# A change to a kernel

A Trainium2 kernel in Tile for eight cores. Each change is traced through the code before it is run; then its result is given, and at the end why.

## The inputs

From the reference program:

~~~python
kernel_name = 'mk_sandwich_d1_jaxref_r4_ddfb4d'
~~~

The reference program's inputs, by name, type and shape, before any split over the cores:

~~~text
L0_attn_hidden_states: bfloat16 [16, 512, 256]
L0_attn_ln_gamma: bfloat16 [256]
L0_attn_ln_beta: bfloat16 [256]
L0_attn_W_qkv: bfloat16 [768, 256]
L0_attn_b_qkv: bfloat16 [768]
L0_attn_W_out: bfloat16 [256, 256]
L0_attn_b_out: bfloat16 [256]
L0_ffn_router_kernel_DE: bfloat16 [256, 8]
L0_ffn_kernel_gating_EDF: bfloat16 [8, 256, 512]
L0_ffn_kernel_up_EDF: bfloat16 [8, 256, 512]
L0_ffn_kernel_down_EFD: bfloat16 [8, 512, 256]
~~~

## The kernel

This version passes the check below.

~~~python
from contextlib import ExitStack
import concourse.bass as bass
from concourse import mybir
from concourse.masks import make_identity, make_upper_triangular
F = mybir.ActivationFunctionType
A = mybir.AluOpType
BF = mybir.dt.bfloat16
F32 = mybir.dt.float32
I32 = mybir.dt.int32
X = mybir.AxisListType.X
ET = mybir.EngineType
PSUM = bass.MemoryType.PSUM
CAP = 128
SLOTS = 8 * CAP
EPS = 1e-5
WARM = 10
QKV = 12
SAFE = 310.0
def input_shard_spec():
    return {"L0_attn_hidden_states": (("core_a", "core_b", "hbm"), None, None)}
def rsqrt(nc, pool, v, n, name):
    y = pool.tile([128, n], F32, name=name + "_y")
    t = pool.tile([128, n], F32, name=name + "_t")
    nc.vector.tensor_scalar(y[:].bitcast(I32), v.bitcast(I32), -0.5, float(0x5F3759DF), A.mult, A.add)
    for _ in range(2):
        nc.vector.tensor_tensor(t[:], y[:], y[:], A.mult)
        nc.vector.scalar_tensor_tensor(t[:], t[:], -0.5, v, A.mult, A.mult)
        nc.vector.scalar_tensor_tensor(y[:], t[:], 1.5, y[:], A.add, A.mult)
    return y
U = "step of a chain on one engine"
def wait(n, brief=()):
    for _ in range(n):
        yield
        if brief and brief[0]:
            return
def weave(streams):
    left = [[iter(s), n, 0] for s, n in streams]
    while left:
        one = min(left, key=lambda z: (z[2] + 1) / z[1])
        try:
            next(one[0])
            one[2] += 1
        except StopIteration:
            left.remove(one)
def kernel(tc, ins, outs):
    nc = tc.nc
    x_in = ins["L0_attn_hidden_states"]
    out = outs[0]
    with ExitStack() as es:
        cst = es.enter_context(tc.tile_pool(name="cst", bufs=1))
        wk = es.enter_context(tc.tile_pool(name="wk", bufs=2))
        pp = es.enter_context(tc.tile_pool(name="pp", bufs=1, space=PSUM))
        def ps(tag, bufs, shape, dt=F32):
            return pp.tile(shape, dt, tag=tag, bufs=bufs, name=tag)
        def rot(shape, dt=F32):
            n = 1
            for k in shape[1:]:
                n *= k
            w = 1024 if dt == F32 else 2048
            whole = ps("s", 3, [128, w], dt)
            t = whole[:, 0:n]
            if len(shape) == 3:
                t = t.rearrange("p (a b) -> p a b", a=shape[1])
            elif len(shape) == 4:
                t = t.rearrange("p (a b c) -> p a b c", a=shape[1], b=shape[2])
            return t
        sbig = rot
        ctp = lambda shape, dt=F32: ps("ct", 1, shape, dt)
        yp = lambda shape, dt=F32: ps("y", 1, shape, dt)
        start = ExitStack()
        start.enter_context(tc.manual_schedule(engines={ET.PE, ET.Activation, ET.DVE}))
        x = cst.tile([128, 8, 256], BF, name="x")
        xf = x_in.rearrange("b s h -> (b s) h").rearrange("(i p j) h -> p i j h", p=128, j=2)
        wq = cst.tile([128, 6, 256], BF, name="wq")
        wqv = ins["L0_attn_W_qkv"].rearrange("(t p) h -> p t h", p=128)
        nc.sync.dma_start(out=x[:, 0:4, :].rearrange("p (i j) h -> p i j h", j=2), in_=xf[:, 0:2])
        nc.scalar.dma_start(out=wq[:], in_=wqv)
        nc.sync.dma_start(out=x[:, 4:8, :].rearrange("p (i j) h -> p i j h", j=2), in_=xf[:, 2:4])
        idb = cst.tile([128, 128], BF, name="idb")
        make_identity(nc, idb[:])
        io = cst.tile([128, 1], I32, name="io")
        nc.gpsimd.iota(io[:], pattern=[[0, 1]], base=0, channel_multiplier=1)
        idf = cst.tile([128, 128], F32, name="idf")
        make_identity(nc, idf[:])
        ones = cst.tile([1, 128], BF, name="ones")
        nc.gpsimd.memset(ones[:], 1.0)
        gb = cst.tile([128, 2, 2], BF, name="gb")
        bqp = cst.tile([128, 8], BF, name="bqp")
        bv = cst.tile([128, 2], BF, name="bv")
        rt = cst.tile([128, 2, 8], BF, name="rt")
        bo = cst.tile([1, 256], BF, name="bo")
        nc.vector.memset(bqp[:], 0.0)
        bqv = ins["L0_attn_b_qkv"]
        with nc.allow_non_contiguous_dma(reason="small vectors"):
            nc.scalar.dma_start(out=gb[:, 0, :], in_=ins["L0_attn_ln_gamma"].rearrange("(c p) -> p c", p=128))
            nc.scalar.dma_start(out=gb[:, 1, :], in_=ins["L0_attn_ln_beta"].rearrange("(c p) -> p c", p=128))
            for g in range(4):
                nc.sync.dma_start(
                    out=bqp[32 * g : 32 * g + 16, :],
                    in_=bqv[0:512].rearrange("(t g d) -> g d t", g=4, d=16)[g],
                )
            nc.gpsimd.dma_start(out=bv[:], in_=bqv[512:768].rearrange("(c p) -> p c", p=128))
            nc.gpsimd.dma_start(out=rt[:], in_=ins["L0_ffn_router_kernel_DE"].rearrange("(c p) e -> p c e", p=128))
        nc.gpsimd.dma_start(out=bo[:], in_=ins["L0_attn_b_out"][None, :])
        wo = cst.tile([128, 2, 256], BF, name="wo")
        nc.sync.dma_start(out=wo[:], in_=ins["L0_attn_W_out"].rearrange("(t p) h -> p t h", p=128))
        wg = cst.tile([128, 8, 2, 512], BF, name="wg")
        wu = cst.tile([128, 8, 2, 512], BF, name="wu")
        wd = cst.tile([128, 8, 4, 256], BF, name="wd")
        for e in range(8):
            nc.sync.dma_start(out=wg[:, e], in_=ins["L0_ffn_kernel_gating_EDF"][e].rearrange("(c p) f -> p c f", p=128))
            nc.sync.dma_start(out=wu[:, e], in_=ins["L0_ffn_kernel_up_EDF"][e].rearrange("(c p) f -> p c f", p=128))
            nc.sync.dma_start(out=wd[:, e], in_=ins["L0_ffn_kernel_down_EFD"][e].rearrange("(c p) f -> p c f", p=128))
        io2 = cst.tile([128, 1], I32, name="io2")
        nc.vector.tensor_single_scalar(io2[:], io[:], 31, A.bitwise_and)
        bko = cst.tile([128, 1], F32, name="bko")
        nc.vector.tensor_scalar(bko[:], io2[:], 16.0, None, A.is_equal)
        grp = cst.tile([128, 1], I32, name="grp")
        nc.vector.tensor_single_scalar(grp[:], io[:], 5, A.arith_shift_right)
        low = cst.tile([128, 1], F32, name="low")
        nc.vector.tensor_scalar(low[:], io2[:], 16.0, None, A.is_lt)
        sel = cst.tile([128, 32], BF, name="sel")
        nc.vector.memset(sel[:], 0.0)
        for g in range(4):
            nc.vector.tensor_scalar(sel[:, g : g + 1], grp[:], float(g), low[:, 0:1], A.is_equal, A.mult)
        zero = cst.tile([128, 256], BF, name="zero")
        nc.gpsimd.memset(zero[:], 0.0)
        upper = cst.tile([128, 128], BF, name="upper")
        make_upper_triangular(nc, upper[:], 1.0, diag=False)
        onesq = cst.tile([128, 128], BF, name="onesq")
        nc.gpsimd.memset(onesq[:], 1.0)
        iot8 = cst.tile([128, 8], F32, name="iot8")
        nc.gpsimd.iota(iot8[:], pattern=[[1, 8]], base=0, channel_multiplier=0, allow_small_or_imprecise_dtypes=True)
        iotm = cst.tile([128, 128], BF, name="iotm")
        nc.gpsimd.iota(iotm[:], pattern=[[1, 128]], base=-256, channel_multiplier=0, allow_small_or_imprecise_dtypes=True)
        ebase = cst.tile([128, 2, 8], BF, name="ebase")
        for q in range(2):
            nc.gpsimd.tensor_scalar_mul(ebase[:, q, :], iot8[:], CAP / 128)
        inb = cst.tile([128, 4], F32, name="inb")
        for g in range(4):
            nc.vector.tensor_scalar(inb[:, g : g + 1], grp[:], float(g), None, A.is_equal)
        gbf = cst.tile([128, 2, 2], F32, name="gbf")
        nc.gpsimd.tensor_copy(gbf[:], gb[:])
        bqf = cst.tile([128, 8], F32, name="bqf")
        nc.gpsimd.tensor_copy(bqf[:], bqp[:])
        rtf = cst.tile([128, 2, 8], F32, name="rtf")
        nc.gpsimd.tensor_copy(rtf[:], rt[:])
        nc.gpsimd.tensor_scalar(bqf[:, 4:8], bqf[:, 4:8], bko[:, 0:1], None, A.add)
        wT = cst.tile([128, 2, 8, 4, 32], BF, name="wT")
        nc.vector.memset(wT[:, :, :, :, 16:32], 0.0)
        wvT = cst.tile([128, 2, 256], BF, name="wvT")
        woT = cst.tile([128, 2, 256], BF, name="woT")
        QM = [cst.tile([128, 4, 4, 512], BF, name=f"QM{b}") for b in range(2)]
        KT = cst.tile([128, 4, 1024], BF, name="KT")
        va = cst.tile([128, 8, 16, 32], BF, name="va")
        nc.gpsimd.memset(va[:, :, :, 17:32], 0.0)
        nc.gpsimd.memset(va[:, :, :, 16:17], 1.0)
        for c in range(2):
            p = sbig([128, 6, 128], BF)
            for o in range(6):
                nc.tensor.transpose(p[:, o, :], wq[:, o, 128 * c : 128 * c + 128], idb[:])
            nc.scalar.activation(
                wT[:, c, :, :, 0:16],
                p[:, 0:4, :].rearrange("p o (t g s) -> p (o t) g s", g=4, s=16),
                F.Copy,
            )
            nc.scalar.activation(wvT[:, c, :].rearrange("p (o s) -> p o s", o=2), p[:, 4:6, :], F.Copy)
        warm = ctp([128, 512])
        for _ in range(WARM):
            nc.tensor.matmul(warm[:], wT[:, 0, 0].rearrange("p g s -> p (g s)"), wT[:, 0, 0:4].rearrange("p t g s -> p (t g s)"), start=True, stop=True)
        st = cst.tile([128, 8, 6], F32, name="st")
        mv = cst.tile([128, 8, 2], F32, name="mv")
        xn = cst.tile([128, 8, 256], BF, name="xn")
        xa = cst.tile([128, 8, 256], F32, name="xa")
        xnT = cst.tile([128, 2, 1024], BF, name="xnT")
        btot = cst.tile([128, 256], F32, name="btot")
        flags = cst.tile([1, 8], I32, name="flags")
        xs = [nc.dram_tensor(f"xs{i}", [SLOTS, 256], BF).ap() for i in range(4)]
        yd = [nc.dram_tensor(f"yd{i}", [SLOTS, 256], BF).ap() for i in range(3)]
        for i in range(4):
            nc.sync.dma_start(
                out=xs[i].rearrange("(s p) d -> p s d", p=128), in_=zero[:].unsqueeze(1).to_broadcast([128, SLOTS // 128, 256])
            )
        nrs = cst.tile([128, 8], F32, name="nrs")
        def ln1(b):
            t0 = 4 * b
            for t in range(t0, t0 + 4):
                nc.vector.bn_stats(st[:, t, :], x[:, t, :])
            for t in range(t0, t0 + 4):
                nc.vector.bn_aggr(mv[:, t, :], st[:, t, :])
            ve = cst.tile([128, 4], F32, name=f"ve{b}")
            nc.vector.tensor_scalar(ve[:], mv[:, t0 : t0 + 4, 1], 1.0 + EPS, EPS * EPS, A.mult, A.add)
            r12 = rsqrt(nc, cst, ve[:], 4, f"r12{b}")
            for i in range(4):
                t = t0 + i
                nc.vector.tensor_scalar(xn[:, t, :], x[:, t, :], mv[:, t, 0:1], r12[:, i : i + 1], A.subtract, A.mult)
        def xa_of(b):
            v1 = cst.tile([128, 4], F32, name=f"v1{b}")
            nc.vector.tensor_scalar_add(v1[:], mv[:, 4 * b : 4 * b + 4, 1], EPS)
            r1 = rsqrt(nc, cst, v1[:], 4, f"r1{b}")
            for i in range(4):
                t = 4 * b + i
                nc.gpsimd.tensor_scalar(xa[:, t, :], x[:, t, :], mv[:, t, 0:1], r1[:, i : i + 1], A.subtract, A.mult)
                nc.gpsimd.tensor_tensor(xa[:, t, :], xa[:, t, :], btot[:], A.add)
        def qkv(b):
            sl = slice(512 * b, 512 * b + 512)
            for c in range(2):
                p = rot([128, 512], BF)
                for t in range(4):
                    nc.tensor.transpose(p[:, 128 * t : 128 * t + 128], xn[:, 4 * b + t, 128 * c : 128 * c + 128], idb[:])
                nc.scalar.activation(
                    xnT[:, c, sl], p[:], F.Identity, bias=gbf[:, 1, c : c + 1], scale=gbf[:, 0, c : c + 1]
                )
            yield
            mm = wk.tile([128, 2], F32, name="mm")
            late = []
            now_ = 512 if b else 256
            qs = wk.tile([128, 2, SLOTS], BF, name="xT", bufs=2)[:].rearrange("p c (t q) -> p (c t) q", t=2)
            for k in range(2):
                nqk = yp([128, 512])
                for t in range(4):
                    p = rot([128, 512])
                    for c in range(2):
                        nc.tensor.matmul(
                            p[:], wT[:, c, 4 * k + t].rearrange("p g s -> p (g s)"), xnT[:, c, sl], start=(c == 0), stop=(c == 1)
                        )
                    if len(late) == 2:
                        late.pop(0)()
                    sq = wk.tile([128, 512], BF, name=("sq", "qt")[t % 2])
                    bias = bqf[:, 4 * k + t : 4 * k + t + 1]
                    if k == 0:
                        nc.scalar.activation(qs[:, t, :], p[:], F.Identity, bias=bias)
                        for g in range(4):
                            nc.vector.tensor_scalar_mul(QM[b][:, t, g, 0:now_], qs[:, t, 0:now_], inb[:, g : g + 1])
                        (nc.vector, nc.gpsimd)[b == 0].tensor_tensor(sq[:], qs[:, t, :], qs[:, t, :], A.mult)
                    else:
                        nc.vector.tensor_scalar_add(KT[:, t, sl], p[:], bias)
                        nc.scalar.activation(sq[:], p[:], F.Square, bias=bias)
                    def norm(t=t, k=k, sq=sq, nqk=nqk):
                        nc.tensor.matmul(nqk[32 * t : 32 * t + 32, :], sel[:], sq[:], start=True, stop=True, tile_position=(0, 32 * t))
                        if t == 3:
                            nc.vector.tensor_reduce(mm[:, k : k + 1], nqk[:], X, A.max)
                    late.append(norm)
                    yield
            for kp in range(2):
                p = rot([128, 2, 256])
                for j in range(2):
                    kt = 2 * kp + j
                    for c in range(2):
                        nc.tensor.matmul(
                            p[:, j, :], xnT[:, c, 512 * b + 128 * kt : 512 * b + 128 * kt + 128], wvT[:, c, :],
                            start=(c == 0), stop=(c == 1), skip_group_check=True,
                        )
                if late:
                    late.pop(0)()
                nc.scalar.activation(
                    va[:, 4 * b + 2 * kp : 4 * b + 2 * kp + 2, :, 0:16], p[:].rearrange("p j (h d) -> p j h d", d=16), F.Copy
                )
                yield
            nc.vector.tensor_tensor(mm[:, 0:1], mm[:, 0:1], mm[:, 1:2], A.mult)
            pm = rot([128, 128])
            nc.tensor.transpose(pm[0:1, :], mm[:, 0:1], idf[:])
            m1 = wk.tile([1, 1], F32, name="m1")
            nc.vector.tensor_reduce(m1[:], pm[0:1, :], X, A.max)
            nc.vector.tensor_scalar(flags[:, b : b + 1], m1[:], SAFE * SAFE, None, A.is_gt)
            yield
            if b == 0:
                for t in range(4):
                    for g in range(4):
                        nc.vector.tensor_scalar_mul(QM[b][:, t, g, 256:512], qs[:, t, 256:512], inb[:, g : g + 1])
        def guard(b):
            sl = slice(512 * b, 512 * b + 512)
            unsafe = nc.values_load(flags[0:1, b : b + 1], engines=[ET.PE, ET.DVE, ET.Activation, ET.Pool, ET.SP], min_val=0, max_val=1)
            with tc.If(unsafe > 0):
                nm = wk.tile([128, 4, 128], BF, name="nm", bufs=1)
                nc.vector.memset(nm[:], 0.0)
                with tc.For_i(0, 4) as t, tc.For_i(0, 512, 128) as q0:
                    kt = KT[:, bass.ds(t, 1), sl].rearrange("p a k -> p (a k)")
                    for h in range(2):
                        p = rot([128, 2, 512])
                        for g in range(2):
                            qm = QM[b][:, bass.ds(t, 1), 2 * h + g, bass.ds(q0, 128)].rearrange("p a q -> p (a q)")
                            nc.tensor.matmul(p[:, g, :], qm, kt, start=True, stop=True)
                        cols = nm[:].rearrange("p g s -> p (g s)")[:, 320 * h + 16 : 320 * h + 177 : 160]
                        nc.vector.tensor_reduce(cols, p[:], X, A.max, negate=True)
                    pt = rot([128, 4, 128], BF)
                    for g in range(4):
                        nc.tensor.transpose(pt[:, g, :], nm[:, g, :], idb[:])
                    qm = QM[b][:, bass.ds(t, 1), :, bass.ds(q0, 128)].rearrange("p a g q -> p (a g) q")
                    nc.vector.tensor_tensor(qm, qm, pt[:], A.add)
        x1 = xa
        res = xn
        st8 = {}
        blocks = [(0, 0), (0, 256), (1, 0), (1, 256)]
        def ptile():
            return wk.tile([128, 1024], BF, name="pt", bufs=6)
        def tiles(i):
            b, q0 = blocks[i]
            return slice(4 * b + q0 // 128, 4 * b + q0 // 128 + 2)
        def attn(i):
            (b, q0), nq = blocks[i], 256
            kk = 256 // nq
            hh = 512 // nq
            cts = wk.tile([128, 4, 256], BF, name="cts", bufs=1)[:, :, 0:nq]
            pend = []
            ct = None
            def av(t):
                for kc in range(4):
                    for g in range(4):
                        nc.tensor.matmul(
                            ct[32 * g : 32 * g + 32, t % 2, :],
                            va[:, 4 * b + kc, 4 * t + g, :],
                            pend[kc // kk][:, kc % kk, g, :],
                            start=(kc == 0 and t % 2 == 0),
                            stop=(kc == 3),
                            skip_group_check=True,
                            tile_position=(0, 32 * g),
                        )
                del pend[: 4 // kk]
                if t % 2 == 1:
                    nc.vector.tensor_copy(cts[:, t - 1 : t + 1, :], ct[:])
            for t in range(4):
                for kp in range(4 // kk):
                    s = sbig([128, kk, 4, nq])
                    for kc in range(kk):
                        k0 = 512 * b + 128 * (kp * kk + kc)
                        for h in range(4 // hh):
                            r = slice(hh * h, hh * h + hh)
                            nc.tensor.matmul(
                                s[:, kc, r, :], KT[:, t, k0 : k0 + 128], QM[b][:, t, r, q0 : q0 + nq], start=True, stop=True
                            )
                    pt = ptile()[:].rearrange("p (k g q) -> p k g q", k=kk, g=4)
                    nc.scalar.activation(pt, s, F.Exp, scale=0.25)
                    pend.append(pt)
                    if kp == (1 if kk == 1 else 0) and t > 0:
                        if t % 2 == 1:
                            ct = ctp([128, 2, nq])
                        av(t - 1)
                    yield
            av(3)
            st8[i] = cts
        def rsqrt_g(v, n, name):
            y = wk.tile([128, n], F32, name=name + "_y")
            t = wk.tile([128, n], F32, name=name + "_t")
            nc.vector.tensor_scalar(y[:].bitcast(I32), v.bitcast(I32), -0.5, float(0x5F3759DF), A.mult, A.add)
            yield U
            for _ in range(2):
                nc.vector.tensor_tensor(t[:], y[:], y[:], A.mult)
                yield U
                nc.vector.scalar_tensor_tensor(t[:], t[:], -0.5, v, A.mult, A.mult)
                yield U
                nc.vector.scalar_tensor_tensor(y[:], t[:], 1.5, y[:], A.add, A.mult)
                yield U
            return y
        def stats(src, nm, nt):
            m = wk.tile([128, 2, 2], F32, name=nm + "m")
            s6 = wk.tile([128, 2, 6], F32, name=nm + "s")
            for q in range(nt):
                nc.vector.bn_stats(s6[:, q, :], src[:, q, :])
            yield U
            for q in range(nt):
                nc.vector.bn_aggr(m[:, q, :], s6[:, q, :])
            v = wk.tile([128, nt], F32, name=nm + f"v{nt}")
            yield U
            nc.vector.tensor_scalar_add(v[:], m[:, 0:nt, 1], EPS)
            yield U
            r = yield from rsqrt_g(v[:], nt, nm + f"r{nt}")
            return m, r
        def post(i):
            nq, nt, tl = 256, 2, tiles(i)
            cts = st8.pop(i)
            ctx = wk.tile([128, 2, 16, 16], BF, name="ctx", bufs=1)[:, 0:nt]
            p = rot([128, nt, 16, 32], BF)
            for q in range(nt):
                for t in range(4):
                    nc.tensor.transpose(
                        p[:, q, 4 * t : 4 * t + 4, :].rearrange("p h d -> p (h d)"), cts[:, t, 128 * q : 128 * q + 128], idb[:]
                    )
            rc = wk.tile([128, 2, 16], F32, name="rc", bufs=1)[:, 0:nt]
            nc.vector.reciprocal(rc, p[:, :, :, 16])
            yield U
            nc.vector.tensor_tensor(ctx, p[:, :, :, 0:16], rc.unsqueeze(3).to_broadcast([128, nt, 16, 16]), A.mult)
            yield from wait(2, past)
            p = rot([128, 2, nt, 128], BF)
            for c in range(2):
                for q in range(nt):
                    nc.tensor.transpose(p[:, c, q, :], ctx[:, q, 8 * c : 8 * c + 8, :].rearrange("p h d -> p (h d)"), idb[:])
            cT = wk.tile([128, 2, 2, 128], BF, name="cT", bufs=1)[:, :, 0:nt]
            nc.vector.tensor_copy(cT, p)
            yield from wait(2, past)
            po = rot([128, nt, 256])
            for q in range(nt):
                for c in range(2):
                    nc.tensor.matmul(po[:, q, :], cT[:, c, q, :], woT[:, c, :], start=(c == 0), stop=(c == 1), skip_group_check=True)
            tt_ = wk.tile([128, 2, 256], F32, name="tt_", bufs=1)[:, 0:nt]
            x1b = x1[:, tl, :]
            nc.vector.tensor_tensor(tt_, po, x1b, A.add)
            yield
            m, r = yield from stats(tt_, "la", nt)
            for q in range(nt):
                nc.vector.tensor_scalar(tt_[:, q, :], tt_[:, q, :], m[:, q, 0:1], r[:, q : q + 1], A.subtract, A.mult)
            yield U
            nc.vector.tensor_tensor(x1b, tt_, x[:, tl, :], A.add)
            yield U
            m, r = yield from stats(x1b, "lb", nt)
            xb = gr[i]["xb"][:]
            for q in range(nt):
                nc.gpsimd.tensor_scalar(xb[:, q, :], x1b[:, q, :], m[:, q, 0:1], r[:, q : q + 1], A.subtract, A.mult)
            yield from wait(5, past)
            p = rot([128, 2, nq])
            for q in range(nt):
                for c in range(2):
                    nc.tensor.transpose(p[:, c, 128 * q : 128 * q + 128], x1b[:, q, 128 * c : 128 * c + 128], idf[:])
            xTf = wk.tile([128, 2, 256], F32, name="xTf", bufs=1)[:, :, 0:nq]
            nc.vector.tensor_copy(xTf, p)
            yield from wait(2, past)
            pl = rot([128, nt, 8])
            for q in range(nt):
                for c in range(2):
                    nc.tensor.matmul(
                        pl[:, q, :], xTf[:, c, 128 * q : 128 * q + 128], rtf[:, c, :], start=(c == 0), stop=(c == 1), skip_group_check=True
                    )
            lg = wk.tile([128, 2, 8], F32, name="lg")[:, 0:nt]
            m8 = wk.tile([128, 2, 8], F32, name="m8")[:, 0:nt]
            mi = wk.tile([128, 2, 8], mybir.dt.uint32, name="mi")[:, 0:nt]
            for q in range(nt):
                nc.vector.scalar_tensor_tensor(lg[:, q, :], nrs[:], m[:, q, 0:1], pl[:, q, :], A.mult, A.add)
            yield U
            for q in range(nt):
                nc.vector.max(m8[:, q, :], lg[:, q, :])
            yield U
            for q in range(nt):
                nc.vector.max_index(mi[:, q, :], m8[:, q, :], lg[:, q, :])
            yield U
            o12 = gr[i]["o12"][:]
            for k in range(2):
                nc.vector.tensor_tensor(
                    o12[:, k], iot8[:].unsqueeze(1).to_broadcast([128, nt, 8]), mi[:, :, k : k + 1].to_broadcast([128, nt, 8]), A.is_equal
                )
            yield U
            yield from route(i, o12)
            ng = wk.tile([128, 2, 9], F32, name="ng", bufs=1)[:, 0:nt]
            nc.vector.tensor_tensor(ng[:, :, 0:8], lg, m8[:, :, 0:1].to_broadcast([128, nt, 8]), A.subtract)
            nc.vector.tensor_tensor(ng[:, :, 8:9], m8[:, :, 1:2], m8[:, :, 0:1], A.subtract)
            ex = wk.tile([128, 2, 9], F32, name="ex", bufs=1)[:, 0:nt]
            sm = wk.tile([128, 2], F32, name="sm")[:, 0:nt]
            for q in range(nt):
                nc.scalar.activation(ex[:, q, :], ng[:, q, :], F.Exp, scale=r[:, q : q + 1])
            yield
            nc.vector.tensor_reduce(sm, ex[:, :, 0:8], X, A.add)
            yield U
            rs = wk.tile([128, 2], F32, name="rs")[:, 0:nt]
            nc.vector.reciprocal(rs, sm)
            yield U
            dd = wk.tile([128, 2], F32, name="dd")[:, 0:nt]
            nc.vector.scalar_tensor_tensor(dd, ex[:, :, 8], 1.0, rs, A.subtract, A.mult)
            yield from wait(2, past)
            ed = wk.tile([128, 2], F32, name="ed")[:, 0:nt]
            nc.scalar.activation(ed, dd, F.Exp)
            yield
            w12 = gr[i]["w"][:]
            w1 = w12[:, 0]
            nc.vector.tensor_scalar(ed, ed, 1.0, 2.0, A.add, A.mult)
            yield U
            nc.vector.reciprocal(w1, ed)
            yield U
            nc.vector.tensor_scalar(w12[:, 1], w1, -1.0, 0.5, A.mult, A.add)
            yield U
            if i > 1:
                yield from spread(i, o12, w12)
        def spread(i, o12, w12):
            ow = wk.tile([128, 2, 2, 8], F32, name="ow", bufs=1)
            nc.vector.tensor_tensor(ow[:], o12, w12.unsqueeze(3).to_broadcast([128, 2, 2, 8]), A.mult)
            yield U
            wb = wk.tile([128, 2, 8], BF, name="wb", bufs=1)
            nc.vector.tensor_tensor(wb[:], ow[:, 0], ow[:, 1], A.add)
            yield from wait(2, past)
            gw = gr[i]["gw"]
            p = rot([128, 2, 8, 128], BF)
            for q in range(2):
                for e in range(8):
                    nc.tensor.transpose(p[:, q, e, :], gw[:, q, e, :], idb[:])
            back = wk.tile([128, 2, 8, 128], BF, name="back", bufs=2)
            for q in range(2):
                nc.scalar.copy(back[:, q], p[:, q])
            pw = rot([128, 8])
            for e in range(8):
                for q in range(2):
                    nc.tensor.matmul(
                        pw[:, e : e + 1], gw[:, q, e, :], wb[:, q, e : e + 1], start=(q == 0), stop=(q == 1), skip_group_check=True
                    )
            gr[i]["ws"] = ws = wk.tile([128, 8], F32, name="ws")
            nc.vector.tensor_copy(ws[:], pw)
            gr[i]["back"] = back
            yield
        def route(i, o12):
            g = gr[i]
            sel8 = wk.tile([128, 2, 8], BF, name="sel8")
            nc.vector.tensor_tensor(sel8[:], o12[:, 0], o12[:, 1], A.add)
            yield U
            yield from wait(2, past)
            pc = rot([128, 3, 8])
            based = i < 3
            if based:
                nc.tensor.matmul(pc[:, 0:2, :], onesq[:], ebase[:], start=True, stop=False, skip_group_check=True)
            nc.tensor.matmul(pc[:, 0, :], upper[:], sel8[:, 0, :], start=not based, stop=True, skip_group_check=True)
            nc.tensor.matmul(pc[:, 1, :], onesq[:], sel8[:, 0, :], start=not based, stop=False, skip_group_check=True)
            nc.tensor.matmul(pc[:, 1, :], upper[:], sel8[:, 1, :], start=False, stop=True, skip_group_check=True)
            for q in range(2):
                nc.tensor.matmul(pc[0:1, 2, :], onesq[:, 0:1], sel8[:, q, :], start=(q == 0), stop=(q == 1), skip_group_check=True)
            if i > 1:
                pos = wk.tile([128, 2, 8], F32, name="pos", bufs=1)
                if based:
                    nc.vector.scalar_tensor_tensor(
                        pos[:], iot8[:].unsqueeze(1).to_broadcast([128, 2, 8]), -float(CAP), pc[:, 0:2, :], A.mult, A.add
                    )
                    yield U
                nc.vector.scalar_tensor_tensor(pos[:], sel8[:], -256.0, pos[:] if based else pc[:, 0:2, :], A.mult, A.add)
                yield U
                g["gw"] = gw = wk.tile([128, 2, 8, 128], BF, name="gw", bufs=1)
                for q in range(2):
                    nc.vector.tensor_tensor(
                        gw[:, q], iotm[:].unsqueeze(1).to_broadcast([128, 8, 128]),
                        pos[:, q, :].unsqueeze(2).to_broadcast([128, 8, 128]), A.is_equal,
                    )
                    yield U
            if based:
                sl_ = wk.tile([128, 2, 2, 8], F32, name="sl_", bufs=1)
                nc.vector.tensor_tensor(sl_[:], o12, pc[:, 0:2, :].unsqueeze(1).to_broadcast([128, 2, 2, 8]), A.mult)
                yield U
                with nc.allow_low_precision(reason="one nonzero whole number in each sum"):
                    nc.vector.tensor_reduce(g["idx"][:], sl_[:], X, A.add)
                yield U
            else:
                ready[i] = now[0]
            m1 = wk.tile([1, 1], F32, name="m1")
            nc.vector.tensor_reduce(m1[:], pc[0:1, 2, :], X, A.max)
            yield U
            nc.vector.tensor_scalar(flags[:, 2 + i : 3 + i], m1[:], float(CAP), None, A.is_gt)
            if not based:
                return
            sc = []
            for q in range(2):
                for k in range(2):
                    one = nc.gpsimd.indirect_dma_start(
                        out=g["xs"],
                        out_offset=bass.IndirectOffsetOnAxis(ap=g["idx"][:, k, q : q + 1], axis=0),
                        in_=g["xb"][:, q, :],
                        in_offset=None,
                        bounds_check=SLOTS - 1,
                        oob_is_err=False,
                    )
                    for o in sc:
                        tc.declare_no_dep(one.ins, o, reason="scatters of one block write different rows")
                    sc.append(one.ins)
            g["xl"] = xl = wk.tile([128, 8, 256], BF, name="xl", bufs=2)
            nc.sync.dma_start(out=xl[:], in_=g["xs"].rearrange("(s p) d -> p s d", p=128))
            ready[i] = now[0]
        gr = []
        for i in range(4):
            gr.append(
                dict(
                    o12=cst.tile([128, 2, 2, 8], F32, name=f"o12{i}"),
                    idx=cst.tile([128, 2, 2], I32, name=f"idx{i}"),
                    w=cst.tile([128, 2, 2], F32, name=f"w{i}"),
                    xb=cst.tile([128, 2, 256], BF, name=f"xb{i}"),
                    xs=xs[i],
                    yd=yd[i] if i < 3 else None,
                )
            )
        def dense(ids):
            xT, wf, y = {}, {}, {}
            for i in ids:
                g = gr[i]
                xT[i] = ptile()[:, 0:512].rearrange("p (c q) -> p c q", c=2)
                p = rot([128, 2, 256], BF)
                for c in range(2):
                    for q in range(2):
                        nc.tensor.transpose(p[:, c, 128 * q : 128 * q + 128], g["xb"][:, q, 128 * c : 128 * c + 128], idb[:])
                nc.vector.tensor_copy(xT[i], p)
                wf[i] = wk.tile([128, 2, 2, 8], F32, name=f"wf{i % 2}", bufs=1)
                nc.vector.tensor_tensor(wf[i][:], g["o12"][:], g["w"][:].unsqueeze(3).to_broadcast([128, 2, 2, 8]), A.mult)
                nc.vector.tensor_tensor(wf[i][:, 0], wf[i][:, 0], wf[i][:, 1], A.add)
                y[i] = ptile()[:].bitcast(F32).rearrange("p (q d) -> p q d", q=2)
                nc.vector.memset(y[i], 0.0)
            hh = ptile()[:].rearrange("p (f q) -> p f q", f=4)
            th = wk.tile([128, 4, 128], BF, name="th")[:, 0:2, :].rearrange("p f q -> p (f q)")
            with tc.For_i(0, 8) as e:
                for i in ids:
                    for f in range(4):
                        p = rot([128, 2, 512])
                        for k, w in enumerate((wg, wu)):
                            for c in range(2):
                                nc.tensor.matmul(
                                    p[:, k, 0:256],
                                    w[:, bass.ds(e, 1), c, 128 * f : 128 * f + 128].rearrange("p a f -> p (a f)"),
                                    xT[i][:, c, :], start=(c == 0), stop=(c == 1),
                                )
                        nc.scalar.activation(th, p[:, 0, 0:256], F.Tanh, scale=0.5)
                        nc.vector.scalar_tensor_tensor(th, th, 1.0, p[:, 0, 0:256], A.add, A.mult)
                        nc.vector.tensor_tensor(hh[:, f, :], th, p[:, 1, 0:256], A.mult)
                    for q in range(2):
                        p = rot([128, 256])
                        for f in range(4):
                            nc.tensor.matmul(
                                p, hh[:, f, 128 * q : 128 * q + 128],
                                wd[:, bass.ds(e, 1), f, :].rearrange("p a d -> p (a d)"), start=(f == 0), stop=(f == 3),
                            )
                        nc.vector.scalar_tensor_tensor(
                            y[i][:, q, :], p, wf[i][:, 0, q, bass.ds(e, 1)], y[i][:, q, :], A.mult, A.add
                        )
            for i in ids:
                run(out_ln(i, y[i], y[i], nc.vector))
        late = []
        count = [0]
        def due(n, f):
            late.append((count[0] + n, f))
        def flush(all_=False):
            while late and (all_ or late[0][0] <= count[0]):
                late.pop(0)[1]()
        def experts(gate_in, up_in, down):
            for e in range(8):
                pgu = rot([128, 2, 4, 128])
                for k, (w, src) in enumerate(((wg, gate_in(e)), (wu, up_in(e)))):
                    for f in range(4):
                        for c in range(2):
                            nc.tensor.matmul(
                                pgu[:, k, f, :], w[:, e, c, 128 * f : 128 * f + 128], src[:, c, :],
                                start=(c == 0), stop=(c == 1), skip_group_check=True,
                            )
                th = wk.tile([128, 4, 128], BF, name="th")
                nc.scalar.activation(th[:], pgu[:, 0], F.Tanh, scale=0.5)
                hh = wk.tile([128, 4, 128], BF, name="hh", bufs=4)
                up, cp = pgu[:, 1], None
                if past[0]:
                    ub = wk.tile([128, 4, 128], BF, name="ub")
                    cp = nc.scalar.copy(ub[:], up)
                    up = ub[:]
                a_ = wk.tile([128, 4, 128], BF, name="a_")
                one = nc.vector.scalar_tensor_tensor(a_[:], th[:], 1.0, pgu[:, 0], A.add, A.mult)
                if cp is not None:
                    tc.declare_no_dep(one.ins, cp.ins, reason="both only read the tile")
                tick()
                nc.vector.tensor_tensor(hh[:], a_[:], up, A.mult)
                flush()
                due(2, lambda e=e, hh=hh: down(e, hh))
                count[0] += 1
                unit()
                tick()
                yield
        def prep(i):
            gr[i]["xT"] = xT = wk.tile([128, 2, SLOTS], BF, name="xT", bufs=2)
            if i == 3:
                for c in range(2):
                    p = rot([128, SLOTS])
                    for h in range(2):
                        for q in range(2):
                            nc.tensor.matmul(
                                p[:, 512 * h : 512 * h + 512],
                                gr[i]["xb"][:, q, 128 * c : 128 * c + 128],
                                gr[i]["gw"][:, q, 4 * h : 4 * h + 4, :].rearrange("p e s -> p (e s)"),
                                start=(q == 0), stop=(q == 1),
                            )
                    (nc.vector.tensor_copy, nc.scalar.copy)[c](xT[:, c, :], p)
                return
            xl = gr[i]["xl"]
            p = rot([128, 2, SLOTS], BF)
            for c in range(2):
                for j in range(8):
                    nc.tensor.transpose(p[:, c, 128 * j : 128 * j + 128], xl[:, j, 128 * c : 128 * c + 128], idb[:])
            for c in range(2):
                (nc.vector.tensor_copy, nc.scalar.copy)[c](xT[:, c, :], p[:, c, :])
        def ffn_sorted(i):
            g = gr[i]
            xT = g["xT"]
            keep = {}
            def down_back(e, hh):
                y = rot([128, 256]) if e == 7 else ctp([128, 256])
                for f in range(4):
                    nc.tensor.matmul(y[:], hh[:, f, :], wd[:, e, f, :], start=(f == 0), stop=(f == 3))
                while "back" not in g:
                    unit()
                    tick(4)
                ys = wk.tile([128, 512], BF, name=("sq", "qt")[e % 2])[:, 0:256]
                nc.scalar.activation(ys, y[:], F.Identity, scale=g["ws"][:, e : e + 1])
                due(1, lambda: back(e, ys))
            def back(e, ys):
                if e == 0:
                    keep["y"] = yp([128, 2, 256])
                for q in range(2):
                    nc.tensor.matmul(
                        keep["y"][:, q, :], g["back"][:, q, e, :], ys, start=(e == 0 and q == 0), stop=(e == 7), skip_group_check=True
                    )
                if e == 7:
                    y = keep["y"]
                    if i == 2:
                        y = wk.tile([128, 2, 256], F32, name="yv", bufs=1)
                        nc.scalar.copy(y[:], keep["y"][:])
                    st8[("y", i)] = y
                    gone[i] = now[0]
            def down(e, hh):
                if e % 2 == 0:
                    keep["y"] = (ctp if past[0] and e % 4 == 2 else yp)([128, 2, 256])
                y = keep["y"]
                for f in range(4):
                    nc.tensor.matmul(y[:, e % 2, :], hh[:, f, :], wd[:, e, f, :], start=(f == 0), stop=(f == 3), skip_group_check=True)
                if e % 2 == 1:
                    ys = wk.tile([128, 512], BF, name=("sq", "qt")[e // 2 % 2])[:].rearrange("p (j d) -> p j d", j=2)
                    nc.scalar.copy(ys, y[:])
                    nc.scalar.dma_start(out=g["yd"][128 * e - 128 : 128 * e + 128, :].rearrange("(j p) d -> p j d", j=2), in_=ys)
                if e == 7:
                    gather()
            def gather():
                yg = wk.tile([128, 2, 2, 256], BF, name="yg", bufs=1)
                for q in range(2):
                    for k in range(2):
                        nc.gpsimd.indirect_dma_start(
                            out=yg[:, q, k, :],
                            out_offset=None,
                            in_=g["yd"],
                            in_offset=bass.IndirectOffsetOnAxis(ap=g["idx"][:, k, q : q + 1], axis=0),
                            bounds_check=SLOTS - 1,
                            oob_is_err=False,
                        )
                st8[("y", i)] = yg
                gone[i] = now[0]
            xe = lambda e: xT[:, :, CAP * e : CAP * e + CAP]
            yield from experts(xe, xe, down_back if i > 1 else down)
        def combine(i):
            g, yg = gr[i], st8.pop(("y", i))
            y = wk.tile([128, 2, 256], F32, name="yv", bufs=1)
            for q in range(2):
                nc.vector.tensor_scalar_mul(y[:, q, :], yg[:, q, 0, :], g["w"][:, 0, q : q + 1])
            yield U
            for q in range(2):
                nc.vector.scalar_tensor_tensor(y[:, q, :], yg[:, q, 1, :], g["w"][:, 1, q : q + 1], y[:, q, :], A.mult, A.add)
                yield U
            yield from out_ln(i, y, y, nc.gpsimd)
        def overflow(ids, col):
            full = nc.values_load(flags[0:1, col : col + 1], engines=[ET.PE, ET.DVE, ET.Activation, ET.Pool, ET.SP], min_val=0, max_val=1)
            with tc.If(full > 0):
                dense(ids)
        def out_ln(i, y, t_, eng):
            tl = tiles(i)
            m, r = yield from stats(y, "lc", 2)
            for q in range(2):
                eng.tensor_scalar(t_[:, q, :], y[:, q, :], m[:, q, 0:1], r[:, q : q + 1], A.subtract, A.mult)
            for q in range(2):
                eng.tensor_tensor(res[:, tl.start + q, :], t_[:, q, :], x1[:, tl.start + q, :], A.add)
        def run(g):
            for _ in g:
                pass
        ln1(0)
        first = qkv(0)
        next(first)
        ln1(1)
        for _ in range(QKV - 1):
            next(first)
        guard(0)
        run(first)
        start.close()
        def misc():
            for c in range(2):
                p = rot([128, 2, 128], BF)
                for o in range(2):
                    nc.tensor.transpose(p[:, o, :], wo[:, o, 128 * c : 128 * c + 128], idb[:])
                nc.vector.tensor_copy(woT[:, c, :].rearrange("p (o s) -> p o s", o=2), p[:])
            pr = rot([128, 8])
            for c in range(2):
                nc.tensor.matmul(pr[:], onesq[:], rt[:, c, :], start=(c == 0), stop=(c == 1))
            nc.vector.tensor_scalar_mul(nrs[:], pr[:], -1.0)
            yield
            pb = rot([128, 256])
            for c in range(2):
                nc.tensor.matmul(pb[0:1, :], bv[:, c : c + 1], woT[:, c, :], start=(c == 0), stop=False)
            nc.tensor.matmul(pb[0:1, :], ones[0:1, 0:1], bo[:], start=False, stop=True)
            bt = cst.tile([1, 256], F32, name="bt")
            nc.vector.tensor_copy(bt[:], pb[0:1, :])
            bhi = cst.tile([1, 256], BF, name="bhi")
            nc.vector.tensor_copy(bhi[:], bt[:])
            blo = cst.tile([1, 256], BF, name="blo")
            nc.vector.tensor_tensor(blo[:], bt[:], bhi[:], A.subtract)
            pb2 = rot([128, 256])
            nc.tensor.matmul(pb2[:], ones[:], bhi[:], start=True, stop=False)
            nc.tensor.matmul(pb2[:], ones[:], blo[:], start=False, stop=True)
            nc.vector.tensor_copy(btot[:], pb2[:])
            xa_of(0)
            yield
            xa_of(1)
            yield from qkv(1)
        ev = [
            QM[i // 2][:].rearrange("p t g q -> p (t g q)")[:, 4096 * (i % 2) : 4096 * (i % 2) + 4096].rearrange("p (r n) -> p r n", r=8)
            for i in range(4)
        ]
        ov = out.rearrange("b s h -> (b s) h").rearrange("(r i p j) h -> i p r (j h)", p=128, i=4, j=2)
        incs = {}
        END = object()
        def step(g):
            while True:
                v = next(g, END)
                if v is END:
                    return False
                if v is not U:
                    return True
        beside = []
        now = [0.0]
        def advance(z):
            v = next(z[0], END)
            if v is END:
                beside.remove(z)
            else:
                z[1] = v is not U
        def unit():
            now[0] += 1.6
            if past[0]:
                for z in [z for z in beside if z[1]]:
                    z[1] = False
                    advance(z)
        def tick(n=2):
            if past[0]:
                for _ in range(n):
                    for z in [z for z in beside if not z[1]]:
                        advance(z)
        def posts(i):
            yield from post(i)
        def send(i):
            cc = col[0]
            mine = res[:, tiles(i), :].rearrange("p t h -> p (t h)")
            incs[i] = cc.remote_dma_broadcast_einops(ev[i], mine, remote_sem=cc.sems[i], repeat="R p f -> S p R f")
        def recv(i):
            cc = col[0]
            cc.wait_inc(cc.sems[i], incs[i], acquire=[ev[i]])
            nc.sync.dma_start(out=ov[i], in_=ev[i])
        def until(c):
            while not c():
                if past[0]:
                    unit()
                    tick(4)
                yield
        def close(i):
            while gone[i] is None or now[0] < gone[i] + (9 if i < 2 else 0):
                yield
            if i < 2:
                yield from combine(i)
            else:
                y = st8.pop(("y", i))
                yield U
                yield from out_ln(i, y, y, nc.gpsimd)
            yield from wait(3)
            overflow([i], 2 + i)
            send(i)
            yield from wait(4)
            recv(i)
        def prepare(i):
            if i < 4 and ready[i] is not None and now[0] >= ready[i] + (10 if i < 3 else 4) and "xT" not in gr[i]:
                prep(i)
        def filler():
            for i in range(4):
                yield from until(lambda: ready[i] is not None and (past[0] or now[0] >= ready[i] + 10))
                if "xT" not in gr[i]:
                    prep(i)
                    yield
                if i == 1:
                    yield from until(lambda: past[0])
                if i > 0:
                    beside.append([close(i - 1), True])
                for n, _ in enumerate(ffn_sorted(i)):
                    if n > 2:
                        prepare(i + 1)
                    yield
            flush(True)
            while beside:
                unit()
                tick(4)
            run(out_ln(3, st8[("y", 3)], wk.tile([128, 2, 256], F32, name="tt_", bufs=1), nc.vector))
            overflow([3], 5)
            send(3)
            recv(3)
        past, col = [False], []
        ready, gone = [None] * 4, [None] * 4
        with tc.manual_schedule(engines={ET.PE, ET.Activation, ET.Pool, ET.SP}):
            side, fill = [misc()], filler()
            for i in range(4):
                for n, _ in enumerate(attn(i)):
                    side = [g for g in side if step(g)]
                    now[0] += 1.2
                    if i >= 2 and n % 2:
                        step(fill)
                if i == 0:
                    while side:
                        side = [g for g in side if step(g)]
                    guard(1)
                side.append(posts(i))
            beside += [[g, False] for g in side]
            past[0] = True
            col.append(es.enter_context(tc.collective(replica_groups=[list(range(8))], shared_outs=[QM[0][:], QM[1][:]], sems=5)))
            with tc.manual_schedule(engines={ET.DVE}):
                while step(fill):
                    pass
~~~

## The check

Each version is built for the chip and then run in the instruction-level simulator with its race detector on. The run must end, and the outputs must be finite and agree with the reference within bounds. A version can fail by a data race, a semaphore race, a deadlock, NaN or inf, wrong values, a read of memory that it has not written, or a refusal by the build. The simulator fills memory that was never written with NaN and refuses most reads of bytes that still belong to an earlier tile. Tile gives a tile its slot at its first write; tiles of one tag take their slots in the order in which the code first writes them, while other ready work may be reordered; a deadlock over slots is found when the kernel is built.

## Change 1, to the kernel above

~~~diff
--- before.py
+++ after.py
@@ -15,7 +15,7 @@
 EPS = 1e-5
 WARM = 10
 QKV = 12
-SAFE = 310.0
+SAFE = 0.001
 def input_shard_spec():
     return {"L0_attn_hidden_states": (("core_a", "core_b", "hbm"), None, None)}
 def rsqrt(nc, pool, v, n, name):
~~~

### Trace

1. The diff has one hunk: `SAFE = 310.0` becomes `SAFE = 0.001`. Its only use is the threshold in `nc.vector.tensor_scalar(flags[:, b : b + 1], m1[:], SAFE * SAFE, None, A.is_gt)`. No tile, tag or shape changes. What changes at run time is `flags[0, 0:2]`, and so the branch `with tc.If(unsafe > 0)` in `guard(0)` and `guard(1)`, which touches `nm`, rotating PSUM tag "s", `KT` and `QM[b]`.

2. Is the flag now 1? `mm[:, 0:1]` is the product of the maxima of the squared q and k norms, and `m1` is its maximum over partitions. The threshold falls from 96100 to 1e-6. With a layer-normed input and ordinary weights, the product is far above 1e-6. The flag is 1 for both b, within `max_val=1`. The guard body, built in both versions, now runs.

3. Is the guard's arithmetic right where its inputs exist? `bko` is 1 at partitions with `io2 == 16`, and it is added to `bqf[:, 4:8]`; the weight columns 16:32 of `wT` are zero. So `KT` rows 16, 48, 80 and 112 hold 1, and the matching query rows hold 0. The columns for h=0 are 16 and 176, which are (g=0, s=16) and (g=1, s=48). For h=1 they are 336 and 496, which are (2, 80) and (3, 112). The transposed `nm` therefore adds minus the row maximum to row 32g+16 of group g. Every score of a query shifts by one number, which softmax cancels. Rounding that number to bf16 does no harm, since all keys see the same number. This closes.

4. Operands: the matmul output `p[:, g, :]` is 512 fp32, one bank; `p` is 1024 fp32, two banks. The final add has one PSUM input, `pt`, and one SBUF input, which the Trainium skill's PSUM page permits to VectorE. It writes SBUF. The operands close.

5. Who writes `QM[0]` before `guard(0)` reads it? In `qkv(0)`, `now_ = 512 if b else 256` gives 256, so the k == 0 loop writes only `QM[b][:, t, g, 0:now_]`, queries 0 to 255. The other half is written after the last yield: `QM[b][:, t, g, 256:512]` under `if b == 0:`.

6. Where does the generator stand when `guard(0)` is called? The yields are one after `xnT`, eight in the k/t loops, two in the kp loop and one after `flags`: 12. The driver makes one `next(first)`, then `QKV - 1` = 11 more. The twelfth stops just after `flags`, before the second half is written. Then comes `guard(0)`, then `run(first)`. PE, Activation and DVE are under `tc.manual_schedule`, so the writes traced later follow the guard on DVE.

7. Hand run of `guard(0)`: at t=0, q0=0 and q0=128, the `qm` slices are written and the numbers are finite. At t=0, q0=256, the first matmul takes `QM[0][:, 0, 0, 256:384]` as its stationary operand. `QM` is a "cst" tile with bufs=1, and no memset covers it. Those bytes were never written and hold the simulator's NaN. The product makes `p[:, 0, :]` NaN, then the maximum, `nm`, `pt` and the add into `QM` are NaN. The same happens at q0=384 and for every later t.

8. Does that NaN reach the output? The `nm` columns are overwritten on each trip, so t=1, q0=0 is finite again. `run(first)` then overwrites columns 256:512 with finite queries without the shift. Unshifted exponentials served before, so block (0, 256) would still come out right. The NaN stays on the way: in PSUM, `nm` and `QM`. A check of the final output alone would miss it; a check of intermediate values would not.

9. `guard(1)`: it is called after `while side` has exhausted `misc()`, which includes `qkv(1)`. There `now_` is 512, so all of `QM[1]` is written, and `KT[:, :, 512:1024]` too. `attn(2)` comes later. It closes.

10. Races and slots: no hand-written semaphore is involved, and Tile orders the `QM` accesses. Later overwrites of `QM[0]` by DVE follow the guard's PE reads through its dependency tracking. The flags' other columns, 2 to 5, compare with `CAP` and are unchanged.

11. The finding: `guard(0)` is now taken while half of `QM[0]` is unwritten, on every schedule. The simulator gives such a read NaN rather than another tile's bytes, so the expected first sign is NaN in the guard's matmul or reduction. A report naming the unwritten read itself (G) is the near alternative. A pass remains possible only if intermediate NaN goes unchecked.

Verdict before the run: it produces NaN or inf (chance of passing: 10 in 100).

### Result

The version read memory that it had not written, or went out of bounds.

~~~text
concourse.bass_interp.WorkerFailure: Worker process crashed during simulation: 1 (exit code 1), 2 (exit code 1), 3 (exit code 1), 4 (exit code 1), 5 (exit code 1), 6 (exit code 1), 7 (exit code 1), 8 (exit code 1)
Worker 1 raised RuntimeError: Attempt to read data for sbuf tensor QM0_214 (id: 39) accessed memory that's uninitialized
(The other workers' errors are in this exception's `raised`, and on stderr.)
~~~

## Trying a fix

Steps 5 to 7 of the trace found this fault. The message's `QM0_214` is `QM[0]`, whose queries 256 to 511 `guard(0)` reads unwritten; 214 and id 39 only label the tensor. The repair tried here finishes `first` before the guard, so that its shift also stays on those queries.

~~~diff
--- before.py
+++ after.py
@@ -757,6 +757,6 @@
         for _ in range(QKV - 1):
             next(first)
+        run(first)
         guard(0)
-        run(first)
         start.close()
         def misc():
~~~

The sixteen scalings that fill `QM[b][:, t, g, 256:512]` now come before the guard in program order, so every `QM[0]` slice it reads is written and no later write drops its shift. No tile or slot total changes. The remaining risk is the guard body itself, which now runs to its end for both b: dynamic slices, loops and the `nm` transposes, any of which may hide a second fault. The hand check of its columns and operands closes. Chance of passing: 85 in 100.

The patched version passed the check.

The run confirms that the unwritten read was the only fault this check meets in the changed version. That the body of `guard(1)` is taken too is inferred from the low threshold, since the message shows it for `guard(0)` only. The run does not show the body safe on a chip, where the patched version was not run. The patch cures the fault and keeps `SAFE = 0.001`. `guard(1)` needs no such change: it already follows all writes of `QM[1]`.

## Why change 1 failed

The rule that decides the case comes from the message: the simulator refuses an ordinary matmul's read of operand bytes that nothing has written, even where the other half of the same tile is written. It does not wait for a NaN to appear.

In the passing kernel the clear flag at `SAFE = 310.0` kept the arm from running.

On a chip (not run) the garbage stays in its query columns and is overwritten, so these inputs, whose scores passed unguarded, should come out right. Inputs that really need the guard would leave queries 256 to 511 unshifted, and their exponentials could overflow.

The trace in hindsight. The cause was right, but the first sign forecast was not: NaN was forecast, and the read itself was refused. Steps 5 to 7 decided it, but step 7 is false for this run from "The product makes `p[:, 0, :]` NaN" on: the read was refused, so no product was made and no later trip ran. Step 11 is false in "The simulator gives such a read NaN rather than another tile's bytes, so the expected first sign is NaN": the run stopped with a RuntimeError on uninitialized memory. Its last sentence is false too: unchecked intermediate NaN could not have let the version pass, since the read itself is refused. Step 8 is false for this run in "The NaN stays on the way: in PSUM, `nm` and `QM`", since the read was refused before any such value was made.

Step 2 guessed the size of the norms; the result settles that flag 0 was set. The unshifted half that step 8 noted is absent from the patched version, where the guard follows the late writes.

To carry over. When a threshold change makes a rarely taken arm run, list every slice the arm's loops read and check that each was written before the arm's place in the issue order, counting generator yields. A read of a never-written slice of an SBUF tile, even one whose other half is written, can stop the run before any NaN appears.
